# A change to a kernel

A Trainium2 kernel in raw Bass. Each change is traced through the code before it is run; then its result is given, and at the end why.

## The inputs

The reference program's inputs, by name, type and shape:

~~~text
x: float32 [32, 112, 256]
ctx_1024: float32 [32, 375, 256]
L0_attn_norm_w: float32 [256]
L0_attn_norm_b: float32 [256]
L0_attn_qkv_w: float32 [768, 256]
L0_attn_qkv_b: float32 [768]
L0_attn_proj_w: float32 [256, 256]
L0_attn_proj_b: float32 [256]
L0_xattn_w_cq: float32 [256]
L0_xattn_b_cq: float32 []
L0_xattn_w_c: float32 [256]
L0_xattn_b_c: float32 []
L0_xattn_w_q: float32 [256]
L0_xattn_b_q: float32 []
L0_xattn_W_l: float32 [256, 1024]
L0_xattn_b_l: float32 [256]
L0_ffn_gate_w: float32 [8, 256]
L0_ffn_correction_bias: float32 [8]
L0_ffn_Wg: float32 [8, 256, 128]
L0_ffn_Wu: float32 [8, 256, 128]
L0_ffn_Wd: float32 [8, 128, 256]
L0_ffn_Wg_s: float32 [256, 128]
L0_ffn_Wu_s: float32 [256, 128]
L0_ffn_Wd_s: float32 [128, 256]
~~~

## The kernel

This version passes the check below. Parts that the changes do not touch are left out, as marked.

~~~python
from contextlib import ExitStack
import numpy as np
import concourse.bass as bass
from concourse import mybir
F32 = mybir.dt.float32
F32R = mybir.dt.float32r
ALU = mybir.AluOpType
ACT = mybir.ActivationFunctionType
AX = mybir.AxisListType.X
P = 128
STREAMS = 4
LN_EPS = 1e-5
# ... lines 13 to 17 left out
def is_first(g):
    return isinstance(g, int) and g == 0
def f32(ap):
    return ap.bitcast(F32)
def decoder_layer(nc, x, ctx, ctx_t, norm_w, norm_b, qkv_wt, qk_b, v_b, proj_wt, proj_b, w_cq, b_cq, w_c, b_c,
                  w_q, b_q, wl_t, b_l, gate_t, corr, wg, wu, wd, wg_s, wu_s, wd_s, ident_in, tri8_in,
                  tri4_in, diag_in, out):
    B, L, D = x.shape
    S = ctx.shape[1]
    KB = D // P
    I = wg.shape[2]
    G = STREAMS
# ... lines 30 to 33 left out
    TOK = G * L
# ... lines 35 to 43 left out
        pe.matmul(dst, a_lo, b_hi, start=first, stop=False, **kw)
        pe.matmul(dst, a_hi, b_lo, start=False, stop=False, **kw)
        return pe.matmul(dst, a_hi, b_hi, start=False, stop=last, **kw)
    outer = ExitStack()
    with outer:
        bank = [outer.enter_context(nc.psum_tensor(f"bank{n}", [P, 512], F32)) for n in range(8)]
        ident = outer.enter_context(nc.sbuf_tensor("ident", [P, P], F32))
        held = outer.enter_context(nc.sbuf_tensor("held", [P, 1 + STREAMS], F32))
        x2_st = outer.enter_context(nc.semaphore("x2_stored"))
        def osb(name, shape, dt=F32):
            return outer.enter_context(nc.sbuf_tensor(name, shape, dt))
        def osem(name):
            return outer.enter_context(nc.semaphore(name))
# ... lines 57 to 129 left out
        def copy_logits(act, g):
            act.wait_ge(lg_mm, g + 1)
            act.activation(lgt[:, :], h_bank[0][0:2 * NEXP, :], ACT.Copy).then_inc(lgt_ok, 1)
        with ExitStack() as c1:
            def sb(name, shape, dt=F32):
                return c1.enter_context(nc.sbuf_tensor(name, shape, dt))
            def sem(name):
                return c1.enter_context(nc.semaphore(name))
# ... lines 138 to 143 stand in the diff
            wqkv_f = ctxf[:, 2:4, :, :].rearrange("p g b d -> p (g b d)").rearrange("p (k n) -> p k n", k=KB)
            wl_f = tmp_all[:, :, :].rearrange("p g (k n) -> p (g k) n", n=D)
            wqkv_hi, wqkv_lo = sb("wqkv_hi", [P, KB, 3 * D], F32R), sb("wqkv_lo", [P, KB, 3 * D], F32R)
            wp_hi, wp_lo = sb("wp_hi", [P, KB, D], F32R), sb("wp_lo", [P, KB, D], F32R)
            wl_hi, wl_lo = sb("wl_hi", [P, 4 * KB, D], F32R), sb("wl_lo", [P, 4 * KB, D], F32R)
# ... lines 149 to 154 stand in the diff
            b3, b_sum = sb("b3", [L, 3]), sb("b_sum", [L, 1])
            diag = sb("diag", [L, G, G])
            mhalf, eps, one, mone, pheld = (sb(n, [L, G]) for n in ("mhalf", "eps", "one", "mone", "pheld"))
            xt = sb("xt", [L, G, D])
            st1, mv1 = sb("st1", [L, G, 6]), sb("mv1", [L, G, 2])
            ln1 = sb("ln1", [L, 10, G])
            hh, res = h3[0:L, :, :], x2n[0:L, :, :]
            h_hi, h_lo = h3_hi0[:, :, 0:TOK], h3_lo0[:, :, 0:TOK]
            v_hi, v_lo = (v[:, :].rearrange("p (k t) -> p k t", k=KB) for v in (shared_hi, shared_lo))
            op_hi = [sb(f"op_hi{j}", [P, 512], F32R) for j in range(G)]
            op_lo = [sb(f"op_lo{j}", [P, 512], F32R) for j in range(G)]
            tmp = [tmp_all[:, j, :] for j in range(G)]
            smx, ssum, sinv = sb("smx", [P, G, 2]), sb("ssum", [P, G, 2]), sb("sinv", [P, G, 2])
# ... lines 168 to 170 left out
            cwc, rdot = sb("cwc", [L, D]), sb("rdot", [L, G])
# ... lines 172 to 179 left out
            smx2, ssum2, sinv2 = sb("smx2", [L, G]), sb("ssum2", [L, G]), sb("sinv2", [L, G])
            m4 = sb("m4", [L, G])
# ... lines 182 to 188 left out
            x4 = ctw
            x4_hi, x4_lo = cw_hi, cw_lo
            w_in, wpl_in, late_in, x_in = sem("qkv_weights_in"), sem("proj_and_l_weights_in"), sem("constants_in"), sem("x_in")
# ... lines 192 to 195 left out
            bias_mm, bias_ok = sem("bias_product"), sem("bias_ready")
            consts = sem("constants_set")
# ... lines 198 to 204 stand in the diff
            g_mm, g_hi_ok, g_lo_ok = sem("probs_proj_product"), sem("probs_proj_hi"), sem("probs_proj_lo")
            ao_mm, x1_ok, st2_ok, mv2_ok = sem("attention_out"), sem("x1_ready"), sem("ln2_stats"), sem("ln2_moments")
            r2a_ok, r2_ok, c_ok, x1b_ok = sem("ln2_var_eps"), sem("ln2_rstd"), sem("c_ready"), sem("x1_biased")
            rdot_ok = sem("row_term_ready")
# ... lines 209 to 211 left out
            s_mm, smx2_ok, exp2_ok, sinv2_ok = sem("similarity"), sem("sim_max"), sem("sim_exp"), sem("sim_inv_sum")
            m4_ok = sem("row_max_ready")
            t_a, a_hi_ok, a_lo_ok = sem("a_transposed"), sem("a_hi_ready"), sem("a_lo_ready")
            c2q_mm, c2q_ok, x3_ok = sem("c2q_product"), sem("c2q_copied"), sem("c_c2q_ready")
            t_x, x_hi_ok, x_lo_ok = sem("x23_transposed"), sem("x23_hi_ready"), sem("x23_lo_ready")
            t_m, mneg_ok, mexp_ok, minv_ok, mrow_ok = sem("m_transposed"), sem("m_max"), sem("m_exp"), sem("m_inv_sum"), sem("b_att_rows")
            t_b, b4_ok, bm_ok, q2c_mm, q2cr_ok = sem("b_att_transposed"), sem("b_att_columns"), sem("b_att_masked"), sem("q2c_product"), sem("q2c_rows")
            t_q, q2c_ok, x4_ok, x4_hi_ok, x4_lo_ok = sem("q2c_transposed"), sem("q2c_ready"), sem("x4_ready"), sem("x4_hi_ready"), sem("x4_lo_ready")
# ... lines 220 to 226 left out
            LN1_STEPS = 10
            block = c1.enter_context(nc.Block())
            @block.sync
            def _(sp):
# ... lines 231 to 283 left out
                for half, w in enumerate((wg_s, wu_s)):
                    sp.dma_start(gate_up_weights(shared_f)[:, half, :, :], w.rearrange("(k p) n -> p k n", p=P)).then_inc(shared_in, 16)
                sp.dma_start(shared_f[:, GU:GU + D], wd_s).then_inc(shared_in, 16)
                sp.wait_ge(x1_ok, G * NGRP)
                sp.wait_ge(x2_st, 16 * (NGRP - 1))
                load_norm(sp, 0)
# ... lines 290 to 302 stand in the diff
                for half in range(KB):
                    for k in range(KB):
                        last = pe.matmul(v_bank[1][:, half:half + 1], wqkv_f[:, k, 2 * D + half * P:2 * D + (half + 1) * P],
# ... lines 306 to 309 left out
                def z_q2c(g, q):
                    if q == 0:
                        pe.wait_ge(x4_lo_ok, g + 1)
                    for j in (2 * q, 2 * q + 1):
                        for k in range(KB):
                            last = mm3(pe, z_of(j), x4_hi[:, j, k, :], x4_lo[:, j, k, :], wl_hi[:, 3 * KB + k, :],
                                       wl_lo[:, 3 * KB + k, :], False, k == KB - 1, skip_group_check=True)
                    last.then_inc(z_mm, 1)
                def group(i, last_group):
# ... lines 319 to 328 stand in the diff
                        for half in range(KB):
                            q = slice(half * P, (half + 1) * P)
                            last = mm3(pe, bank[j][:, half * D:(half + 1) * D], op_hi[j][0:L, q], op_lo[j][0:L, q],
                                       op_hi[j][0:L, D:2 * D], op_lo[j][0:L, D:2 * D], True, True)
                        last.then_inc(sc_mm, 1)
                    def v_product(half):
                        pe.wait_ge(h_lo_ok, ev[G - 1])
# ... lines 336 to 350 left out
                    def attention_out(j):
                        if j == 0:
                            pe.wait_ge(v_lo_ok, KB * (i + 1))
                        pe.wait_ge(g_lo_ok, ev[j])
                        t = slice(j * L, (j + 1) * L)
                        for k in range(KB):
                            n = slice(k * D, (k + 1) * D)
                            last = mm3(pe, bank[j][0:L, 0:D], v_hi[:, k, t], v_lo[:, k, t], op_hi[j][:, n], op_lo[j][:, n],
                                       k == 0, k == KB - 1)
                        last.then_inc(ao_mm, 1)
# ... lines 361 to 372 left out
                    def similarity(j):
# ... lines 374 to 379 left out
                        last.then_inc(s_mm, 1)
                    qk_product(0)
                    qk_product(1)
                    qk_product(2)
                    qk_product(3)
                    scores(0)
# ... lines 386 to 404 stand in the diff
                    turn_c(3)
# ... lines 406 to 418 left out
                    pe.wait_ge(m4_ok, G * (i + 1))
                    pe.transpose(m_bank[0:G, 0:L], m4[:, :], ident[0:L, 0:L]).then_inc(t_m, 1)
                    for j in range(G):
                        pe.wait_ge(a_lo_ok, ev[j])
                        for b in range(NSB):
                            t = slice(b * L, (b + 1) * L)
# ... lines 425 to 430 stand in the diff
                        pe.wait_ge(x3_ok, ev[j])
                        for k in range(2 * KB):
                            last = pe.transpose(bank[j][:, k * L:(k + 1) * L], tmp[j][0:L, k * P:(k + 1) * P], ident[0:L, 0:L])
                        last.then_inc(t_x, 1)
                        if j == 0:
                            pe.transpose(m_bank[0:L, P:P + G], mrow[:, :], ident[0:G, 0:G]).then_inc(t_b, 1)
# ... lines 437 to 445 left out
                    def z_c2q(j):
# ... lines 447 to 449 left out
                        for k in range(2 * KB):
                            t = slice(k * L, (k + 1) * L)
                            mm3(pe, z_of(j), op_hi[j][:, t], op_lo[j][:, t], wl_hi[:, KB + k, :], wl_lo[:, KB + k, :], False, False,
                                skip_group_check=True)
                            if j == 0 and k == 0:
                                for h in range(KB):
                                    last = pe.transpose(m_bank[:, h * G:(h + 1) * G], q2c_row[:, h * P:(h + 1) * P], ident[0:G, 0:G])
# ... lines 457 to 466 stand in the diff
                        z_q2c(i, 0)
                        z_q2c(i, 1)
                    if last_group:
# ... lines 470 to 475 stand in the diff
                    group(i, False)
                group(NGRP - 1, True)
            @block.scalar
            def _(act):
                def residual(g):
                    act.wait_ge(x_in, 16 * (g + 1))
                    act.wait_ge(ln1_step, LN1_STEPS * (g + 1))
                    if not is_first(g):
                        act.wait_ge(x1_ok, G * g)
                    for j in range(G):
                        act.activation(res[:, j, :], xt[:, j, :], ACT.Identity, bias=ln1[:, 9, j:j + 1],
                                       scale=ln1[:, 7, j:j + 1]).then_inc(res0_ok, 1)
                def context_hi(i, j):
                    act.wait_ge(cx_in[j], 32 * (i + 1))
                    act.activation(ctxt_hi[:, j, :, 0:S], ctxtf[:, j, :, :], ACT.Copy)
                    act.activation(ctx_hi[:, j, :, :], ctxf[0:SB, j, :, :], ACT.Copy).then_inc(cx_hi_ok, 1)
# ... lines 492 to 519 stand in the diff
                        act.activation(v_hi[:, half, :], v_bank[half][:, 0:TOK], ACT.Identity,
                                       bias=v_bias[:, half:half + 1]).then_inc(v_hi_ok, 1)
                    def probs_proj_high(j):
                        act.wait_ge(g_mm, ev[j])
                        act.activation(op_hi[j][:, :], bank[j][:, :], ACT.Copy).then_inc(g_hi_ok, 1)
                    def c_high(j):
                        act.wait_ge(t_c, ev[j])
                        tc = bank[j][:, 0:KB * L].rearrange("p (k t) -> p k t", k=KB)
                        act.activation(ct[:, j, :, :], tc, ACT.Copy).then_inc(ct_ok, 1)
                        act.activation(c_hi[:, j, :, :], tc, ACT.Copy).then_inc(c_hi_ok, 1)
# ... lines 530 to 553 stand in the diff
                    c_high(0)
                    c_high(1)
                    c_high(2)
                    c_high(3)
                    c_weighted_high(0)
                    c_weighted_high(1)
                    c_weighted_high(2)
                    c_weighted_high(3)
                    for j in range(G):
                        act.wait_ge(smx2_ok, ev[j])
                        act.activation(tmp[j][0:L, 0:S], bank[j][0:L, 0:S], ACT.Exp, bias=smx2[:, j:j + 1],
                                       accum_out=ssum2[:, j:j + 1]).then_inc(exp2_ok, 1)
                    for j in range(G):
                        act.wait_ge(t_a, ev[j])
                        act.activation(op_hi[j][0:SB, 0:NSB * L], bank[j][0:SB, 0:NSB * L], ACT.Copy).then_inc(a_hi_ok, 1)
                    act.wait_ge(mneg_ok, i + 1)
                    act.activation(mexp[:, :], m_bank[0:G, 0:L], ACT.Exp, bias=mneg[:, :], accum_out=msum[:, :]).then_inc(mexp_ok, 1)
                    for j in range(G):
# ... lines 572 to 582 stand in the diff
                    if last:
                        x4_high(i)
# ... lines 585 to 605 stand in the diff
                group(NGRP - 1, True)
            @block.gpsimd
            def _(pool):
                def ln1_scalars(g):
                    pool.wait_ge(mv1_ok, G * (g + 1))
                    if not is_first(g):
# ... lines 612 to 631 left out
                def residual_bias(g):
                    for j in range(G):
                        pool.wait_ge(res0_ok, G * g + j + 1)
                        pool.tensor_tensor(res[:, j, :], res[:, j, :], pb_wide[:, :], ALU.add).then_inc(res_ok, 1)
                def context_lo(i, j):
# ... lines 637 to 649 stand in the diff
                        pool.tensor_tensor(r2a[:, j:j + 1], mv2[:, j, 1:2], eps[:, j:j + 1], ALU.add).then_inc(r2a_ok, 1)
                        pool.wait_ge(r2a_ok, ev[j])
                        pool.tensor_tensor(r2[:, j:j + 1], r2a[:, j:j + 1], mhalf[:, j:j + 1], ALU.pow).then_inc(r2_ok, 1)
                    def c_weighted(j):
                        pool.wait_ge(ct_ok, ev[j])
                        pool.tensor_tensor(pheld[:, j:j + 1], one[:, 0:1], one[:, 0:1], ALU.add)
# ... lines 656 to 666 left out
                    for j in range(G):
                        pool.wait_ge(c_ok, ev[j])
                        if j == 0:
                            pool.wait_ge(x2_st, 16 * (i + 1))
# ... lines 671 to 697 stand in the diff
                        dve.bn_aggr(mv1[:, j, :], st1[:, j, :]).then_inc(mv1_ok, 1)
                def normalise_h(g):
                    dve.wait_ge(ln1_step, LN1_STEPS * (g + 1))
                    if not is_first(g):
                        dve.wait_ge(t_h, G * g)
# ... lines 703 to 722 stand in the diff
                        dve.wait_ge(sc_mm, ev[j])
                        dve.reduce_max(smx[:, j, :], bank[j][:, :].rearrange("p (h k) -> p h k", h=KB), AX, negate=True).then_inc(smx_ok, 1)
                    def inv_sum(j):
                        dve.wait_ge(exp_ok, ev[j])
                        dve.reciprocal(sinv[:, j, :], ssum[:, j, :]).then_inc(sinv_ok, 1)
                    def probs_low(j):
# ... lines 729 to 735 stand in the diff
                        dve.wait_ge(ao_mm, ev[j])
                        dve.tensor_tensor(x1[:, j, :], bank[j][0:L, 0:D], res[:, j, :], ALU.add).then_inc(x1_ok, 1)
                    def x1_stats(j):
                        dve.wait_ge(x1_ok, ev[j])
                        dve.bn_stats(st2[:, j, :], x1[:, j, :]).then_inc(st2_ok, 1)
                    def x1_moments(j):
                        dve.wait_ge(st2_ok, ev[j])
                        dve.tensor_copy(held[0:L, 1 + j:2 + j], mhalf[:, 0:1])
                        dve.bn_aggr(mv2[:, j, :], st2[:, j, :]).then_inc(mv2_ok, 1)
                    def c_rows(j):
                        dve.wait_ge(r2_ok, ev[j])
                        dve.wait_ge(mv2_ok, ev[j])
                        dve.tensor_scalar(c[:, j, :], x1[:, j, :], mv2[:, j, 0:1], r2[:, j:j + 1], ALU.subtract, ALU.mult).then_inc(c_ok, 1)
                    def v_low(half):
                        dve.wait_ge(v_hi_ok, KB * i + half + 1)
                        dve.scalar_tensor_tensor(v_lo[:, half, :], v_bank[half][:, 0:TOK], v_bias[:, half:half + 1],
                                                 f32(v_hi[:, half, :]), ALU.add, ALU.subtract).then_inc(v_lo_ok, 1)
                    def probs_proj_low(j):
                        dve.wait_ge(g_hi_ok, ev[j])
                        dve.tensor_tensor(op_lo[j][:, :], bank[j][:, :], f32(op_hi[j][:, :]), ALU.subtract).then_inc(g_lo_ok, 1)
                    def c_low(j):
                        dve.wait_ge(c_hi_ok, ev[j])
                        dve.tensor_tensor(c_lo[:, j, :, :], bank[j][:, 0:KB * L].rearrange("p (k t) -> p k t", k=KB),
                                          f32(c_hi[:, j, :, :]), ALU.subtract).then_inc(c_lo_ok, 1)
# ... lines 760 to 836 stand in the diff
                            dve.reduce_max(mneg[:, :], m_bank[0:G, 0:L], AX, negate=True).then_inc(mneg_ok, 1)
# ... lines 838 to 843 stand in the diff
                    dve.tensor_scalar(mrow[:, :], mexp[:, :], minv[:, 0:1], None, ALU.mult).then_inc(mrow_ok, 1)
                    for j in range(G):
                        dve.wait_ge(c2q_ok, ev[j])
# ... lines 847 to 860 stand in the diff
                                          ALU.subtract).then_inc(x_lo_ok, 1)
# ... lines 862 to 880 stand in the diff
                        x2_sum(i, 0)
                        x2_sum(i, 1)
# ... lines 883 to 890 left out
                dve.memset(held[:, 0:1], 0.0).then_inc(x2_ok, PAIRS)
# ... lines 892 to 898 stand in the diff
                dve.tensor_scalar(nwq[:, :], nw[:, :], ATT_SCALE, None, ALU.mult).then_inc(nwq_ok, 1)
                dve.wait_ge(nwq_ok, 1)
                normalise_h(0)
                dve.wait_ge(w_split, QKV_SPLITS // 2)
                for k in range(KB):
                    for n, scale in qkv_parts:
                        dve.scalar_tensor_tensor(wqkv_lo[:, k, n], wqkv_f[:, k, n], scale[:, k:k + 1], f32(wqkv_hi[:, k, n]),
                                                 ALU.mult, ALU.subtract).then_inc(w_split, 1)
                dve.wait_ge(bias_mm, 1)
                dve.tensor_tensor(qk_bias[:, :], m_bank[0:L, :], qk_bias0[:, :], ALU.add).then_inc(qk_bias_ok, 1)
# ... lines 909 to 916 stand in the diff
                dve.wait_ge(late_in, 16 * LATE_LOADS)
                dve.reduce_sum(b_sum[:, :], b3[:, :], AX).then_inc(b_sum_ok, 1)
# ... lines 919 to 927 left out
        with ExitStack() as c2:
            def sb(name, shape, dt=F32):
                return c2.enter_context(nc.sbuf_tensor(name, shape, dt))
            def sem(name):
                return c2.enter_context(nc.semaphore(name))
# ... lines 933 to 1239 left out
def kernel(**inputs):
# ... lines 1241 to 1243 left out
    D = a["x"].shape[2]
# ... lines 1245 to 1266 left out
~~~

## The check

Each version is built for the chip and then run in the instruction-level simulator with its race detector on. The run must end, and the outputs must be finite and agree with the reference within bounds. A version can fail by a data race, a semaphore race, a deadlock, NaN or inf, wrong values, a read of memory that it has not written, or a refusal by the build. The simulator fills memory that was never written with NaN and refuses most reads of bytes that still belong to an earlier tile. The race detector takes semaphore waits and drains, with what follows from them, as order. Queue order serves between TensorE's matmuls and transposes, except in the row-tile case below; on another engine it does not order a compute instruction's write after an earlier compute instruction's read, whatever the distance. It also counts as data races, when nothing orders them, two engines on one PSUM bank and 32-partition quadrant, reads included; two matmuls from different row tiles of one tiling mode into one bank and quadrant; and two Pool instructions in which different Q7 cores both read or both write the same 16 partitions, the cores being counted from each operand's start partition. A wait on an engine's compute instruction covers its earlier compute instructions. Most reads of SBUF or PSUM bytes last written under another tensor's name are refused, padding included.

## Change 1, to the kernel above

~~~diff
--- before.py
+++ after.py
@@ -138,6 +138,7 @@
             v_bank = bank[6:8]
             z_bank = bank[4:6]
             m_bank = bank[6]
+            t_bank = bank[7]
             ctxf = sb("ctxf", [P, G, NSB, D])
             tmp_all = sb("tmp", [P, G, 512])
             assert 2 * NSB == 3 * KB
@@ -149,6 +150,8 @@
             nw, nb, nwq = sb("nw", [P, KB]), sb("nb", [P, KB]), sb("nwq", [P, KB])
             nb_wide = sb("nb_wide", [P, KB, L])
             qk_bias, qk_bias0 = sb("qk_bias", [L, 2 * D]), sb("qk_bias0", [L, 2 * D])
+            qk_rows, qk_row_hi = sb("qk_rows", [P, 2 * D], F32R), sb("qk_row_hi", [2, 2 * D], F32R)
+            two_ones = sb("two_ones", [P, L], F32R)
             v_bias, v_bias0 = sb("v_bias", [P, KB]), sb("v_bias0", [P, KB])
             pb_wide, bl_wide, wc_wide = sb("pb_wide", [L, D]), sb("bl_wide", [L, D]), sb("wc_wide", [L, D])
             wcq, wq = sb("wcq", [P, KB]), sb("wq", [P, KB])
@@ -198,7 +201,8 @@
             st1_ok, mv1_ok, ln1_step = sem("ln1_stats"), sem("ln1_moments"), sem("ln1_scalars")
             hh_ok, res0_ok, res_ok = sem("hh_ready"), sem("residual_scaled"), sem("residual_ready")
             t_h, h_hi_ok, h_lo_ok = sem("h_transposed"), sem("h_hi_ready"), sem("h_lo_ready")
-            qk_mm, qk_f_ok, qk_hi_ok, qk_lo_ok = sem("qk_product"), sem("qk_biased"), sem("qk_hi_ready"), sem("qk_lo_ready")
+            rows_set, rows_ok = sem("bias_rows_set"), sem("bias_rows_ready")
+            qk_mm, qk_hi_ok, qk_lo_ok = sem("qk_product"), sem("qk_hi_ready"), sem("qk_lo_ready")
             v_mm, v_hi_ok, v_lo_ok = sem("v_product"), sem("v_hi_ready"), sem("v_lo_ready")
             sc_mm, smx_ok, exp_ok, sinv_ok = sem("scores_product"), sem("scores_max"), sem("scores_exp"), sem("scores_inv_sum")
             w_hi_ok, w_lo_ok = sem("probs_hi_ready"), sem("probs_lo_ready")
@@ -290,13 +294,13 @@
                 group(NGRP - 1, True)
             @block.tensor
             def _(pe):
-                def turn_h(g):
-                    for j in range(G):
-                        pe.wait_ge(hh_ok, G * g + j + 1)
-                        for k in range(KB):
-                            t = pe.transpose(bank[j][:, k * L:(k + 1) * L], hh[:, j, k * P:(k + 1) * P], ident[0:L, 0:L])
-                        t.then_inc(t_h, 1)
-                turn_h(0)
+                def turn_h(g, j, dst):
+                    pe.wait_ge(hh_ok, G * g + j + 1)
+                    for k in range(KB):
+                        t = pe.transpose(dst[:, k * L:(k + 1) * L], hh[:, j, k * P:(k + 1) * P], ident[0:L, 0:L])
+                    t.then_inc(t_h, 1)
+                for j in range(G):
+                    turn_h(0, j, bank[j])
                 pe.wait_ge(wide, 1)
                 for k in range(KB):
                     pe.matmul(m_bank[0:L, :], nb_wide[:, k, :], wqkv_f[:, k, 0:2 * D], start=(k == 0), stop=(k == KB - 1))
@@ -319,10 +323,11 @@
                     ev = [G * i + j + 1 for j in range(G)]
                     def qk_product(j):
                         pe.wait_ge(h_lo_ok, ev[j])
+                        pe.matmul(bank[j][0:L, :], two_ones[:, :], qk_rows[:, :], start=True, stop=False)
                         for k in range(KB):
                             t = slice(j * L, (j + 1) * L)
                             last = mm3(pe, bank[j][0:L, :], h_hi[:, k, t], h_lo[:, k, t], wqkv_hi[:, k, 0:2 * D],
-                                       wqkv_lo[:, k, 0:2 * D], k == 0, k == KB - 1)
+                                       wqkv_lo[:, k, 0:2 * D], False, k == KB - 1)
                         last.then_inc(qk_mm, 1)
                     def scores(j):
                         pe.wait_ge(qk_lo_ok, ev[j])
@@ -386,19 +391,19 @@
                     scores(1)
                     scores(2)
                     scores(3)
+                    if not is_first(i):
+                        z_q2c(i - 1, 0)
+                        z_q2c(i - 1, 1)
                     v_product(0)
                     probs_proj(0)
                     v_product(1)
                     probs_proj(1)
                     probs_proj(2)
+                    attention_out(0)
                     probs_proj(3)
-                    attention_out(0)
                     attention_out(1)
                     attention_out(2)
                     attention_out(3)
-                    if not is_first(i):
-                        z_q2c(i - 1, 0)
-                        z_q2c(i - 1, 1)
                     turn_c(0)
                     turn_c(1)
                     turn_c(2)
@@ -425,6 +430,9 @@
                             last = mm3(pe, bank[j][0:L, 0:D], op_hi[j][0:SB, t], op_lo[j][0:SB, t], ctx_hi[:, j, b, :],
                                        ctx_lo[:, j, b, :], b == 0, b == NSB - 1)
                         last.then_inc(c2q_mm, 1)
+                    if not last_group:
+                        for j in range(2):
+                            turn_h(i + 1, j, t_bank[:, j * KB * L:(j + 1) * KB * L])
                     for j in range(2):
                         if j == 0:
                             pe.wait_ge(mrow_ok, i + 1)
@@ -457,10 +465,11 @@
                                 last.then_inc(t_q, 1)
                     z_c2q(0)
                     z_c2q(1)
+                    if not last_group:
+                        pe.wait_ge(h_lo_ok, G * (i + 1) + 2)
+                        for j in range(2, G):
+                            turn_h(i + 1, j, t_bank[:, (j - 2) * KB * L:(j - 1) * KB * L])
                     z_c2q(2)
-                    if not last_group:
-                        pe.wait_ge(x_lo_ok, ev[G - 1])
-                        turn_h(i + 1)
                     z_c2q(3)
                     if last_group:
                         turn_h3(pe, 0)
@@ -470,6 +479,7 @@
                         pe.wait_ge(gate_ok, 1)
                         logits(pe, 0, h3_hi0, h3_lo0)
                 pe.wait_ge(bias_ok, 2)
+                pe.wait_ge(rows_ok, 1)
                 pe.wait_ge(w_split, QKV_SPLITS)
                 group(0, False)
                 with pe.Fori(1, NGRP - 1) as i:
@@ -492,28 +502,27 @@
                 def x4_high(g):
                     act.wait_ge(x4_ok, g + 1)
                     act.activation(x4_hi[:, :, :, :], x4[:, :, :, :], ACT.Copy).then_inc(x4_hi_ok, 1)
-                def h_high(g):
-                    for j in range(G):
-                        act.wait_ge(t_h, G * g + j + 1)
-                        act.activation(h_hi[:, :, j * L:(j + 1) * L], bank[j][:, 0:KB * L].rearrange("p (k t) -> p k t", k=KB),
-                                       ACT.Copy).then_inc(h_hi_ok, 1)
+                def h_high(g, j, src):
+                    act.wait_ge(t_h, G * g + j + 1)
+                    act.activation(h_hi[:, :, j * L:(j + 1) * L], src.rearrange("p (k t) -> p k t", k=KB),
+                                   ACT.Copy).then_inc(h_hi_ok, 1)
                 def group(i, last):
                     ev = [G * i + j + 1 for j in range(G)]
                     def qk_high(j):
-                        act.wait_ge(qk_f_ok, ev[j])
-                        act.activation(op_hi[j][0:L, :], tmp[j][0:L, :], ACT.Copy).then_inc(qk_hi_ok, 1)
+                        act.wait_ge(qk_mm, ev[j])
+                        act.activation(op_hi[j][0:L, :], bank[j][0:L, :], ACT.Copy).then_inc(qk_hi_ok, 1)
                     def exps(j):
                         act.wait_ge(smx_ok, ev[j])
                         for half in range(KB):
                             n = slice(half * D, (half + 1) * D)
-                            e = act.activation(tmp[j][:, n], bank[j][:, n], ACT.Exp, bias=smx[:, j, half:half + 1],
+                            e = act.activation(bank[j][:, n], bank[j][:, n], ACT.Exp, bias=smx[:, j, half:half + 1],
                                                accum_out=ssum[:, j, half:half + 1])
                         e.then_inc(exp_ok, 1)
                     def probs_high(j):
                         act.wait_ge(sinv_ok, ev[j])
                         for half in range(KB):
                             n = slice(half * D, (half + 1) * D)
-                            w = act.activation(op_hi[j][:, n], tmp[j][:, n], ACT.Copy, scale=sinv[:, j, half:half + 1])
+                            w = act.activation(op_hi[j][:, n], bank[j][:, n], ACT.Copy, scale=sinv[:, j, half:half + 1])
                         w.then_inc(w_hi_ok, 1)
                     def v_high(half):
                         act.wait_ge(v_mm, KB * i + half + 1)
@@ -530,24 +539,23 @@
                     def c_weighted_high(j):
                         act.wait_ge(ctw_ok, ev[j])
                         act.activation(cw_hi[:, j, :, :], ctw[:, j, :, :], ACT.Copy).then_inc(cw_hi_ok, 1)
+                    qk_high(0)
+                    qk_high(1)
                     if not is_first(i):
                         x4_high(i - 1)
-                    qk_high(0)
-                    qk_high(1)
-                    context_hi(i, 3)
                     qk_high(2)
                     qk_high(3)
                     exps(0)
+                    exps(1)
                     probs_high(0)
-                    exps(1)
                     exps(2)
                     probs_high(1)
                     exps(3)
+                    v_high(0)
                     probs_high(2)
                     probs_high(3)
-                    v_high(0)
+                    probs_proj_high(0)
                     v_high(1)
-                    probs_proj_high(0)
                     probs_proj_high(1)
                     probs_proj_high(2)
                     probs_proj_high(3)
@@ -572,11 +580,14 @@
                         act.wait_ge(c2q_mm, ev[j])
                         act.wait_ge(sinv2_ok, ev[j])
                         act.activation(tmp[j][0:L, 0:D], bank[j][0:L, 0:D], ACT.Copy, scale=sinv2[:, j:j + 1]).then_inc(c2q_ok, 1)
+                    if not last:
+                        for j in range(2):
+                            h_high(i + 1, j, t_bank[:, j * KB * L:(j + 1) * KB * L])
                     for j in range(G):
                         act.wait_ge(t_x, ev[j])
                         act.activation(op_hi[j][:, 0:2 * KB * L], bank[j][:, 0:2 * KB * L], ACT.Copy).then_inc(x_hi_ok, 1)
-                        if j % 2 and not last:
-                            context_hi(i + 1, j // 2)
+                        if j == 1 and not last:
+                            context_hi(i + 1, 0)
                         if j == 1 and last:
                             act.wait_ge(shared_in, 48)
                             act.activation(shared_hi[:, 0:GU + D], shared_f[:, :], ACT.Copy).then_inc(shared_hi_ok, 1)
@@ -585,21 +596,26 @@
                         h3_high(act, 0, h3_hi0)
                         copy_logits(act, 0)
                     else:
-                        h_high(i + 1)
+                        for j in range(2, G):
+                            h_high(i + 1, j, t_bank[:, (j - 2) * KB * L:(j - 1) * KB * L])
+                        residual(i + 1)
+                        context_hi(i + 1, 1)
                         context_hi(i + 1, 2)
-                        residual(i + 1)
+                        context_hi(i + 1, 3)
                 act.wait_ge(nwq_ok, 1)
                 for k in range(KB):
                     for n, scale in qkv_parts:
                         act.activation(wqkv_hi[:, k, n], wqkv_f[:, k, n], ACT.Copy, scale=scale[:, k:k + 1]).then_inc(w_split, 1)
+                for j in range(G):
+                    h_high(0, j, bank[j][:, 0:KB * L])
                 context_hi(0, 0)
-                h_high(0)
                 context_hi(0, 1)
                 residual(0)
                 act.wait_ge(wpl_in, 32)
                 act.activation(wp_hi[:, :, :], wp_f[:, :, :], ACT.Copy)
                 act.activation(wl_hi[:, :, :], wl_f[:, :, :], ACT.Copy).then_inc(w2_hi_ok, 1)
                 context_hi(0, 2)
+                context_hi(0, 3)
                 group(0, False)
                 with act.Fori(1, NGRP - 1) as i:
                     group(i, False)
@@ -637,13 +653,16 @@
                     pool.wait_ge(cx_hi_ok, G * i + j + 1)
                     pool.tensor_tensor(ctxt_lo[:, j, :, 0:S], ctxtf[:, j, :, :], f32(ctxt_hi[:, j, :, 0:S]), ALU.subtract)
                     pool.tensor_tensor(ctx_lo[:, j, :, :], ctxf[0:SB, j, :, :], f32(ctx_hi[:, j, :, :]), ALU.subtract).then_inc(cx_lo_ok, 1)
+                def x4_low(g):
+                    pool.wait_ge(x4_hi_ok, g + 1)
+                    pool.tensor_tensor(x4_lo[:, :, :, :], x4[:, :, :, :], f32(x4_hi[:, :, :, :]), ALU.subtract).then_inc(x4_lo_ok, 1)
                 def group(i, last):
                     ev = [G * i + j + 1 for j in range(G)]
-                    for j in range(G):
-                        pool.wait_ge(qk_hi_ok, ev[j])
-                        pool.tensor_tensor(op_lo[j][0:L, :], tmp[j][0:L, :], f32(op_hi[j][0:L, :]), ALU.subtract).then_inc(qk_lo_ok, 1)
+                    context_lo(i, 1)
+                    if not is_first(i):
+                        x4_low(i - 1)
+                    residual_bias(i)
                     context_lo(i, 2)
-                    residual_bias(i)
                     context_lo(i, 3)
                     def rstd2(j):
                         pool.wait_ge(mv2_ok, ev[j])
@@ -671,27 +690,28 @@
                         pool.tensor_tensor(x2b[:, j, :], x1[:, j, :], bl_wide[:, :], ALU.add).then_inc(x1b_ok, 1)
                     if not last:
                         ln1_scalars(i + 1)
+                        pool.wait_ge(x3_ok, ev[G - 1])
                         context_lo(i + 1, 0)
-                        context_lo(i + 1, 1)
                     else:
                         rstd3(pool, 0)
+                        x4_low(i)
                 pool.wait_ge(consts, 6)
                 ln1_scalars(0)
                 pool.wait_ge(late_in, 16 * LATE_LOADS)
                 context_lo(0, 0)
-                context_lo(0, 1)
                 group(0, False)
                 with pool.Fori(1, NGRP - 1) as i:
                     group(i, False)
                 group(NGRP - 1, True)
             @block.vector
             def _(dve):
+                def ln1_stats(g, j):
+                    if j == 0:
+                        dve.wait_ge(x_in, 16 * (g + 1))
+                        if not is_first(g):
+                            dve.wait_ge(ln1_step, LN1_STEPS * g)
+                    dve.bn_stats(st1[:, j, :], xt[:, j, :]).then_inc(st1_ok, 1)
                 def ln1_moments(g):
-                    dve.wait_ge(x_in, 16 * (g + 1))
-                    if not is_first(g):
-                        dve.wait_ge(ln1_step, LN1_STEPS * g)
-                    for j in range(G):
-                        dve.bn_stats(st1[:, j, :], xt[:, j, :]).then_inc(st1_ok, 1)
                     dve.wait_ge(st1_ok, G * (g + 1))
                     dve.tensor_copy(held[0:L, 0:1], mhalf[:, 0:1])
                     for j in range(G):
@@ -703,20 +723,16 @@
                     for j in range(G):
                         dve.tensor_scalar(hh[:, j, :], xt[:, j, :], mv1[:, j, 0:1], ln1[:, 6, j:j + 1], ALU.subtract,
                                           ALU.mult).then_inc(hh_ok, 1)
-                def x4_low(g):
-                    dve.wait_ge(x4_hi_ok, g + 1)
-                    dve.tensor_tensor(x4_lo[:, :, :, :], x4[:, :, :, :], f32(x4_hi[:, :, :, :]), ALU.subtract).then_inc(x4_lo_ok, 1)
                 def x2_sum(g, q):
                     dve.wait_ge(x1b_ok, G * (g + 1))
                     dve.wait_ge(z_mm, PAIRS * g + q + 1)
                     dve.tensor_tensor(x2b[:, 2 * q:2 * q + 2, :], z_bank[q][0:L, :].rearrange("p (g d) -> p g d", g=2),
                                       x2b[:, 2 * q:2 * q + 2, :], ALU.add).then_inc(x2_ok, 1)
-                def h_low(g):
-                    for j in range(G):
-                        dve.wait_ge(h_hi_ok, G * g + j + 1)
-                        t = slice(j * L, (j + 1) * L)
-                        dve.tensor_tensor(h_lo[:, :, t], bank[j][:, 0:KB * L].rearrange("p (k t) -> p k t", k=KB),
-                                          f32(h_hi[:, :, t]), ALU.subtract).then_inc(h_lo_ok, 1)
+                def h_low(g, j, src):
+                    dve.wait_ge(h_hi_ok, G * g + j + 1)
+                    t = slice(j * L, (j + 1) * L)
+                    dve.tensor_tensor(h_lo[:, :, t], src.rearrange("p (k t) -> p k t", k=KB),
+                                      f32(h_hi[:, :, t]), ALU.subtract).then_inc(h_lo_ok, 1)
                 def group(i, last):
                     ev = [G * i + j + 1 for j in range(G)]
                     def score_max(j):
@@ -729,7 +745,7 @@
                         dve.wait_ge(w_hi_ok, ev[j])
                         for half in range(KB):
                             n = slice(half * D, (half + 1) * D)
-                            w = dve.scalar_tensor_tensor(op_lo[j][:, n], tmp[j][:, n], sinv[:, j, half:half + 1], f32(op_hi[j][:, n]),
+                            w = dve.scalar_tensor_tensor(op_lo[j][:, n], bank[j][:, n], sinv[:, j, half:half + 1], f32(op_hi[j][:, n]),
                                                          ALU.mult, ALU.subtract)
                         w.then_inc(w_lo_ok, 1)
                     def x1_sum(j):
@@ -760,77 +776,90 @@
                     def c_weighted_low(j):
                         dve.wait_ge(cw_hi_ok, ev[j])
                         dve.tensor_tensor(cw_lo[:, j, :, :], ctw[:, j, :, :], f32(cw_hi[:, j, :, :]), ALU.subtract).then_inc(cw_lo_ok, 1)
-                    def qk_biased(j):
-                        dve.wait_ge(qk_mm, ev[j])
-                        dve.tensor_tensor(tmp[j][0:L, :], bank[j][0:L, :], qk_bias[:, :], ALU.add).then_inc(qk_f_ok, 1)
-                    qk_biased(0)
-                    qk_biased(1)
-                    qk_biased(2)
-                    qk_biased(3)
-                    score_max(0)
-                    if not is_first(i):
-                        x4_low(i - 1)
-                    inv_sum(0)
-                    score_max(1)
-                    score_max(2)
-                    probs_low(0)
-                    inv_sum(1)
-                    score_max(3)
-                    inv_sum(2)
-                    probs_low(1)
-                    inv_sum(3)
-                    probs_low(2)
-                    v_low(0)
-                    probs_low(3)
-                    v_low(1)
-                    probs_proj_low(0)
-                    probs_proj_low(1)
-                    probs_proj_low(2)
-                    probs_proj_low(3)
-                    dve.wait_ge(res_ok, G * (i + 1))
-                    x1_sum(0)
-                    x1_sum(1)
-                    x1_stats(0)
-                    x1_stats(1)
-                    x1_moments(0)
-                    x1_sum(2)
-                    x1_moments(1)
-                    x1_sum(3)
-                    x1_stats(2)
-                    c_rows(0)
-                    x1_moments(2)
-                    x1_stats(3)
-                    c_rows(1)
-                    x1_moments(3)
-                    c_low(0)
-                    c_rows(2)
-                    c_rows(3)
-                    if not is_first(i):
-                        x2_sum(i - 1, 0)
-                    c_low(1)
-                    c_low(2)
-                    c_low(3)
-                    c_weighted_low(0)
-                    c_weighted_low(1)
-                    c_weighted_low(2)
-                    if not is_first(i):
-                        x2_sum(i - 1, 1)
-                    c_weighted_low(3)
-                    for j in range(G):
-                        dve.wait_ge(s_mm, ev[j])
-                        dve.reduce_max(smx2[:, j:j + 1], bank[j][0:L, 0:S], AX, negate=True).then_inc(smx2_ok, 1)
+                    def qk_low(j):
+                        dve.wait_ge(qk_hi_ok, ev[j])
+                        dve.tensor_tensor(op_lo[j][0:L, :], bank[j][0:L, :], f32(op_hi[j][0:L, :]), ALU.subtract).then_inc(qk_lo_ok, 1)
+                    def row_term(j):
                         dve.wait_ge(c_ok, ev[j])
                         if j:
                             dve.wait_ge(rdot_ok, ev[j - 1])
                         dve.scalar_tensor_tensor(cwc[:, :], c[:, j, :], 1.0, wc_wide[:, :], ALU.mult, ALU.mult,
                                                  accum_out=rdot[:, j:j + 1]).then_inc(rdot_ok, 1)
-                    for j in range(G):
-                        dve.wait_ge(smx2_ok, ev[j])
-                        dve.wait_ge(rdot_ok, ev[j])
-                        dve.scalar_tensor_tensor(m4[:, j:j + 1], rdot[:, j:j + 1], b_sum[:, 0:1], smx2[:, j:j + 1], ALU.add,
-                                                 ALU.subtract).then_inc(m4_ok, 1)
-                        dve.wait_ge(exp2_ok, ev[j])
-                        dve.reciprocal(sinv2[:, j:j + 1], ssum2[:, j:j + 1]).then_inc(sinv2_ok, 1)
+                    def sim_max(j):
+                        dve.wait_ge(s_mm, ev[j])
+                        dve.reduce_max(smx2[:, j:j + 1], bank[j][0:L, 0:S], AX, negate=True).then_inc(smx2_ok, 1)
+                    qk_low(0)
+                    qk_low(1)
+                    qk_low(2)
+                    qk_low(3)
+                    score_max(0)
+                    score_max(1)
+                    inv_sum(0)
+                    score_max(2)
+                    inv_sum(1)
+                    probs_low(0)
+                    score_max(3)
+                    inv_sum(2)
+                    if not is_first(i):
+                        x2_sum(i - 1, 0)
+                    probs_low(1)
+                    inv_sum(3)
+                    if not is_first(i):
+                        x2_sum(i - 1, 1)
+                    v_low(0)
+                    probs_low(2)
+                    probs_low(3)
+                    probs_proj_low(0)
+                    v_low(1)
+                    probs_proj_low(1)
+                    probs_proj_low(2)
+                    dve.wait_ge(res_ok, G * (i + 1))
+                    x1_sum(0)
+                    x1_stats(0)
+                    probs_proj_low(3)
+                    x1_moments(0)
+                    x1_sum(1)
+                    x1_stats(1)
+                    x1_sum(2)
+                    x1_moments(1)
+                    c_rows(0)
+                    x1_stats(2)
+                    x1_sum(3)
+                    x1_moments(2)
+                    c_rows(1)
+                    x1_stats(3)
+                    c_low(0)
+                    x1_moments(3)
+                    c_rows(2)
+                    c_low(1)
+                    c_weighted_low(0)
+                    c_rows(3)
+                    c_weighted_low(1)
+                    c_low(2)
+                    c_low(3)
+                    c_weighted_low(2)
+                    c_weighted_low(3)
+                    row_term(0)
+                    row_term(1)
+                    sim_max(0)
+                    if not last:
+                        ln1_stats(i + 1, 0)
+                    sim_max(1)
+                    if not last:
+                        ln1_stats(i + 1, 1)
+                    sim_max(2)
+                    if not last:
+                        ln1_stats(i + 1, 2)
+                    sim_max(3)
+                    if not last:
+                        ln1_stats(i + 1, 3)
+                        ln1_moments(i + 1)
+                    row_term(2)
+                    row_term(3)
+                    dve.wait_ge(smx2_ok, ev[G - 1])
+                    dve.wait_ge(rdot_ok, ev[G - 1])
+                    dve.scalar_tensor_tensor(m4[:, :], rdot[:, :], b_sum[:, 0:1], smx2[:, :], ALU.add,
+                                             ALU.subtract).then_inc(m4_ok, G)
                     for j in range(G):
                         if j == 1:
                             dve.wait_ge(t_m, i + 1)
@@ -838,6 +867,11 @@
                         dve.wait_ge(a_hi_ok, ev[j])
                         dve.tensor_tensor(op_lo[j][0:SB, 0:NSB * L], bank[j][0:SB, 0:NSB * L], f32(op_hi[j][0:SB, 0:NSB * L]),
                                           ALU.subtract).then_inc(a_lo_ok, 1)
+                        if j == 1:
+                            dve.wait_ge(exp2_ok, ev[G - 1])
+                            dve.reciprocal(sinv2[:, :], ssum2[:, :]).then_inc(sinv2_ok, G)
+                    if not last:
+                        normalise_h(i + 1)
                     dve.wait_ge(mexp_ok, i + 1)
                     dve.reciprocal(minv[:, :], msum[:, :]).then_inc(minv_ok, 1)
                     dve.wait_ge(minv_ok, i + 1)
@@ -847,14 +881,15 @@
                         dve.tensor_tensor(tmp[j][0:L, D:2 * D], tmp[j][0:L, 0:D], c[:, j, :], ALU.mult).then_inc(x3_ok, 1)
                         if j == 0 and last:
                             moments3(dve, 0)
-                        elif j == 0:
-                            ln1_moments(i + 1)
                         if j == 1:
                             dve.wait_ge(t_b, i + 1)
                             dve.tensor_copy(b4[:, :], m_bank[0:L, P:P + G]).then_inc(b4_ok, 1)
                             dve.wait_ge(b4_ok, i + 1)
                             dve.tensor_tensor(bm[:, :, :], diag[:, :, :], b4[:, :].unsqueeze(2).to_broadcast([L, G, G]),
                                               ALU.mult).then_inc(bm_ok, 1)
+                    if not last:
+                        for j in range(2):
+                            h_low(i + 1, j, t_bank[:, j * KB * L:(j + 1) * KB * L])
                     for j in range(G):
                         dve.wait_ge(x_hi_ok, ev[j])
                         dve.tensor_tensor(op_lo[j][:, 0:2 * KB * L], bank[j][:, 0:2 * KB * L], f32(op_hi[j][:, 0:2 * KB * L]),
@@ -862,19 +897,17 @@
                         if j == 1:
                             dve.wait_ge(q2c_mm, i + 1)
                             dve.tensor_copy(q2c_row[:, :], m_bank[0:G, D:2 * D]).then_inc(q2cr_ok, 1)
-                    if not last:
-                        normalise_h(i + 1)
                     dve.wait_ge(t_q, i + 1)
                     dve.tensor_copy(q2c[:, :, :], m_bank[:, 0:KB * G].rearrange("p (k g) -> p k g", k=KB)).then_inc(q2c_ok, 1)
                     if not last:
-                        h_low(i + 1)
+                        for j in range(2, G):
+                            h_low(i + 1, j, t_bank[:, (j - 2) * KB * L:(j - 1) * KB * L])
                     dve.wait_ge(q2c_ok, i + 1)
                     for k in range(KB):
                         w = dve.tensor_tensor(x4[:, :, k, :], ct[:, :, k, :], q2c[:, k, :].unsqueeze(2).to_broadcast([P, G, L]), ALU.mult)
                     w.then_inc(x4_ok, 1)
                     if last:
                         normalise3(dve, 0)
-                        x4_low(i)
                         h3_low(dve, 0, h3_hi0, h3_lo0)
                         dve.wait_ge(shared_hi_ok, 1)
                         dve.tensor_tensor(shared_lo[:, 0:GU + D], shared_f[:, :], f32(shared_hi[:, 0:GU + D]), ALU.subtract).then_inc(shared_lo_ok, 1)
@@ -892,7 +925,13 @@
                 dve.wait_ge(x2_ok, PAIRS)
                 dve.memset(f32(ctxt_hi[:, :, :, S:SP_]), 0.0).then_inc(consts, 1)
                 dve.memset(f32(ctxt_lo[:, :, :, S:SP_]), 0.0).then_inc(consts, 1)
+                dve.memset(f32(qk_rows[:, :]), 0.0).then_inc(rows_set, 1)
+                dve.memset(f32(two_ones[:, :]), 0.0).then_inc(rows_set, 1)
+                dve.wait_ge(rows_set, 2)
+                dve.memset(f32(two_ones[0:2, :]), 1.0).then_inc(rows_set, 1)
                 dve.wait_ge(consts, 6)
+                for j in range(G):
+                    ln1_stats(0, j)
                 ln1_moments(0)
                 dve.wait_ge(w_in, 16 * QKV_LOADS)
                 dve.tensor_copy(nb_wide[:, :, :], nb[:, :].unsqueeze(2).to_broadcast([P, KB, L])).then_inc(wide, 1)
@@ -909,8 +948,14 @@
                 dve.tensor_tensor(v_bias[:, :], v_bank[1][:, 0:KB], v_bias0[:, :], ALU.add).then_inc(bias_ok, 1)
                 dve.wait_ge(qk_bias_ok, 1)
                 dve.tensor_scalar(qk_bias[:, 0:D], qk_bias[:, 0:D], ATT_SCALE, None, ALU.mult).then_inc(bias_ok, 1)
-                h_low(0)
                 dve.wait_ge(bias_ok, 2)
+                dve.tensor_copy(qk_row_hi[:, :], qk_bias[0:2, :]).then_inc(rows_set, 1)
+                dve.wait_ge(rows_set, 4)
+                dve.tensor_tensor(qk_rows[0:2, :], qk_bias[0:2, :], f32(qk_row_hi[:, :]), ALU.subtract).then_inc(rows_set, 1)
+                dve.wait_ge(rows_set, 5)
+                dve.tensor_copy(qk_rows[0:1, :], f32(qk_row_hi[0:1, :])).then_inc(rows_ok, 1)
+                for j in range(G):
+                    h_low(0, j, bank[j][:, 0:KB * L])
                 dve.wait_ge(w2_hi_ok, 1)
                 dve.tensor_tensor(wp_lo[:, :, :], wp_f[:, :, :], f32(wp_hi[:, :, :]), ALU.subtract).then_inc(w2_split, 1)
                 dve.tensor_tensor(wl_lo[:, :, :], wl_f[:, :, :], f32(wl_hi[:, :, :]), ALU.subtract).then_inc(w2_split, 1)
~~~

### Trace

1. The diff, in order.
 - t_bank = bank[7], a second name for v_bank[1].
 - New tiles qk_rows, qk_row_hi, two_ones; new semaphores rows_set, rows_ok; qk_f_ok removed.
 - turn_h takes one j and a destination; the first group still uses bank[j].
 - qk_product starts with a bias matmul.
 - z_q2c(i-1) moves ahead of v_product.
 - turn_h(i+1, 0..1) goes to halves of t_bank after c2q; turn_h(i+1, 2..3) goes to the same halves after z_c2q(1).
 - ACT: h_high by j; qk_high, exps and probs_high work on bank[j] instead of tmp; context_hi calls move.
 - Pool: x4_low arrives, qk low leaves, context_lo moves.
 - DVE: ln1_stats split out, qk_low added, row terms, m4 and sinv2 merged, h_low by j, preamble builds bias rows.

2. Bias rows: does anything read them early? Two memsets take rows_set to 2, the wait for 2 precedes `two_ones[0:2, :]` = 1.0, which makes 3. After bias_ok 2, the copy into qk_row_hi makes 4. `dve.wait_ge(rows_set, 4)` precedes the subtraction into rows 0..1 (5), and the wait for 5 precedes overwriting row 0 with hi. Row 1 keeps the low part, row 0 the high part, and rows 2..127 are zero. PE has `pe.wait_ge(rows_ok, 1)` before group 0, and a wait on a compute instruction covers the earlier compute instructions of its engine. The product is hi + lo on every row, so the bias is kept. qk_bias has equal rows, since nb_wide is a broadcast over L.

3. Accumulation flags: the bias matmul has start=True over bank[j][0:L, :], all 512 columns; mm3 follows with first False. One group per bank, so its bits are cleared once. Sound.

4. In-place work in bank[j]: qk_high reads after qk_mm, qk_low after qk_hi_ok, scores after qk_lo_ok. exps(j) waits smx_ok, which follows the DVE read; inv_sum waits exp_ok; probs_high waits sinv_ok; probs_low waits w_hi_ok. Each hand-over of the bank between ACT and DVE carries a wait. ACT writes fp32 into PSUM, which is a legal 4-byte write.

5. Counts: `m4_ok, G` and `sinv2_ok, G` add 4 once where four single increments stood, so thresholds G*(i+1) and ev[j] are still reached. sinv2 waits exp2_ok ev[3], and m4 waits all of smx2_ok and rdot_ok. st1_ok gets 4 per group from ln1_stats, and ln1_moments waits G*(g+1). These close.

6. x4 path: ACT x4_high(i-1) now follows qk_high(1); Pool x4_low waits x4_hi_ok = i; z_q2c(i-1, 0) waits x4_lo_ok = i. Does PE wait there on anything after it? ACT needs only qk_mm and x4_ok, Pool needs cx_hi_ok G*i+2 for its context_lo(i, 1), raised at the end of the previous ACT group. No cycle is seen. x2_sum needs z_mm, which z_q2c raises before v_product.

7. Deadlock over the transposes: PE waits h_lo_ok G*(i+1)+2 after z_c2q(1). DVE raises it after the x3 loop, from h_hi_ok; ACT raises that after its c2q copies from t_h, and the first pair of turn_h stands ahead of the x3 transposes. No cycle.

8. t_bank against v: bank 7 was last read by v_low(1); attention_out waits v_lo_ok KB*(i+1) before any turn_h(i+1). Ordered.

9. t_bank within a pair. Two halves of one bank are filled by `for j in range(2): turn_h(i + 1, j, t_bank[:, j * KB * L:(j + 1) * KB * L])`. With i = 0: turn_h(1, 0) waits hh_ok 5, writes columns 0..KB*L-1 of bank 7, t_h = 5. turn_h(1, 1) waits hh_ok 6 and writes the next KB*L columns of bank 7, t_h = 6. ACT's h_high(1, 0) has `act.wait_ge(t_h, G * g + j + 1)`, that is 5, and reads all 128 partitions of bank 7. Does anything hold turn_h(1, 1) until that read ends? PE waits only hh_ok 6, which normalise_h raises independently of h_high. Does anything hold h_high(1, 0) until t_h is 6? ACT's earlier waits are c2q_mm and sinv2_ok; PE raises c2q_mm before turn_h, so they say nothing of the second transpose. PE's write and ACT's read of one bank, same four quadrants, are unordered.

10. Does disjointness of the columns help? The Trainium skill's PSUM page says to guard by bank and quadrant, not by address: different columns of the same bank and quadrant still collide.

11. The same pair on the readers: DVE's h_low(1, 0) waits h_hi_ok 5 and reads bank 7; ACT's h_high(1, 1) waits t_h 6 and reads bank 7. Before h_low, DVE waits c2q_ok and t_b, neither of which follows h_high(1, 1). So ACT's second read and DVE's first are also unordered, and the check counts two reads by two engines. In the old form each j had its own bank[j], so no two j shared one.

12. Second pair: `pe.wait_ge(h_lo_ok, G * (i + 1) + 2)` makes 6 at i = 0, so the first pair is fully read before turn_h(1, 2) overwrites. But turn_h(1, 3) and h_high(1, 2) meet as in step 9, with t_h 7 and hh_ok 8 (already there). The wait guards the reuse of the halves, not the sharing inside a pair. It recurs in every group but the last.

13. Other moves, briefly: Pool's context_lo(i+1, 0) waits cx_hi_ok, raised in ACT's x_hi loop at j == 1, which depends on t_x and on Pool work that stands ahead of that call, such as ln1_scalars(i+1), not on the call itself; no cycle. context_hi(0, 3) depends on loads in lines left out.

14. Weighing: the bias rows, in-place softmax and merged counts close. The unordered accesses to bank 7 (PE write against ACT read, ACT read against DVE read) are closed by no printed wait and exist on every schedule as missing order, first met in group 0 preparing group 1. Forecast: a data race in PSUM bank 7.

Verdict before the run: it fails with a data race (chance of passing: 7 in 100).

### Result

The version deadlocked.

~~~text
DeadlockException: Deadlock detected!
simulate(): machine quiescent with 26 timeline(s) still parked — deadlock:
  core 0 I-115: parked on SemWait { wait: SyncWait { sync_type: semaphore, id: 140, ant_name: Some("hh_ready"), wait_mode: sem_ge_reg, wait_value: None, wait_reg: Some("SP_tmp_111") }, receive_overhead_ns: 0 }
  core 0 I-1584: parked on SemWait { wait: SyncWait { sync_type: semaphore, id: 172, ant_name: Some("c_transposed"), wait_mode: sem_ge_imm, wait_value: Some(4), wait_reg: None }, receive_overhead_ns: 8 }
[cut]
~~~

## Trying a fix

I-1584 waits for `c_transposed` 4, which is `c_high(3)` on ACT in group 0. I-115 waits for `hh_ready`, likely a load behind the same stall; the message is cut there. `turn_c(3)` likely needs `c_ok` 4, raised by `c_rows(3)`. The new DVE order puts `c_weighted_low(0)` ahead of `c_rows(3)`. That call waits for `cw_hi_ok` 1, which ACT raises only after `c_high(3)`, closing a circle. A repair needs all four `c_rows` before the first `c_weighted_low`; swapping the two lines does that and keeps the interleave. Behind it stand the bank 7 races of steps 9, 11 and 12. Waiting for a whole pair in `h_high` and `h_low` orders PE, ACT and DVE there without serialising the two transposes.

~~~diff
--- before.py
+++ after.py
@@ -504,5 +504,5 @@
                     act.activation(x4_hi[:, :, :, :], x4[:, :, :, :], ACT.Copy).then_inc(x4_hi_ok, 1)
                 def h_high(g, j, src):
-                    act.wait_ge(t_h, G * g + j + 1)
+                    act.wait_ge(t_h, G * g + 2 * (j // 2) + 2)
                     act.activation(h_hi[:, :, j * L:(j + 1) * L], src.rearrange("p (k t) -> p k t", k=KB),
                                    ACT.Copy).then_inc(h_hi_ok, 1)
@@ -730,5 +730,5 @@
                                       x2b[:, 2 * q:2 * q + 2, :], ALU.add).then_inc(x2_ok, 1)
                 def h_low(g, j, src):
-                    dve.wait_ge(h_hi_ok, G * g + j + 1)
+                    dve.wait_ge(h_hi_ok, G * g + 2 * (j // 2) + 2)
                     t = slice(j * L, (j + 1) * L)
                     dve.tensor_tensor(h_lo[:, :, t], src.rearrange("p (k t) -> p k t", k=KB),
@@ -833,6 +833,6 @@
                     c_rows(2)
                     c_low(1)
+                    c_rows(3)
                     c_weighted_low(0)
-                    c_rows(3)
                     c_weighted_low(1)
                     c_low(2)
~~~

With `c_rows(3)` first, `turn_c(3)` and `c_high(3)` can run before DVE waits for `cw_hi_ok`. The pair thresholds are G*g+2 and G*g+4: PE issues both transposes of a pair before it waits for `h_lo_ok`, and ACT makes both copies before its next work, so no new circle arises. The risk is a missing order in left-out lines, such as bank reuse or context loads, that the deadlock hid. A pass is likelier than not. Chance of passing: 77 in 100.

The patched version passed the check.

The pass confirms that the three edits together suffice; it was not run on a chip. The swap cures the deadlock. The pair waits order bank 7, but no run showed that race or tested them alone. They give up the overlap of copies inside a pair, and in group 0, where each j has its own bank, they add order that is not needed. "A repair needs all four `c_rows`" is too strong: `c_weighted_high(0)` ahead of `c_high(3)` could also break the circle, if Pool's order in the left-out lines lets `ctw_ok` reach 1 by then. The need of `turn_c(3)` was a marked guess at left-out lines; the pass supports it, since `c_rows(3)` raises only `c_ok` and the higher thresholds of the other two edits cannot lift a deadlock.

## Why change 1 failed

The deciding rule is in-order issue: the Trainium skill's PSUM page calls the ScalarE and VectorE queues strict FIFO, so a parked wait holds back everything queued behind it. The old DVE order put `c_rows(3)` before every `c_weighted_low`, which kept the producer ahead of the wait. A chip would hang too (not run).

The trace in hindsight. No step visited the DVE reorder around `c_weighted_low(0)`. Step 1 shrank that hunk to "qk_low added, row terms, m4 and sinv2 merged" and dropped the moved `c_rows(3)`. Steps 6, 7 and 13 tested cycles only for x4, the transposes and `context_lo`, and step 14 weighed no other order, so the verdict named the wrong fault. Setting the printed ACT list beside the new DVE list shows the cycle.

The race of steps 9, 11 and 12 follows from the check's bank rule, but no run showed it: group 0 stops before the first `turn_h(1, 0)`. The patched version lacks that race, since ACT starts its copies only after both transposes of the pair, and DVE its subtractions only after both ACT copies.

To carry over. When a change reorders calls on one in-order queue, lay the new order beside the other queues' orders and follow each moved wait back to its producer, checking that no producer stands behind the waiting instruction.
